# A change to a kernel

A Trainium2 kernel in raw Bass. Each change is traced through the code before it is run; then its result is given, and at the end why.

## The inputs

The reference program's inputs, by name, type and shape:

~~~text
L0_attn_x: float32 [4, 1024, 512]
L0_attn_qkv_w: float32 [1536, 512]
L0_attn_qkv_norm_w: float32 [512]
L0_attn_proj_w: float32 [512, 512]
L0_attn_proj_norm_w: float32 [512]
L0_attn_norm_w: float32 [512]
L0_attn_s: float32 [16]
L0_ffn_w_gate: float32 [2048, 512]
L0_ffn_w_up: float32 [2048, 512]
L0_ffn_w_down: float32 [512, 2048]
~~~

## The kernel

This version passes the check below. Parts that the changes do not touch are left out, as marked.

~~~python
import numpy as np
import concourse.bass as bass
from concourse import mybir
F32, F16, U32, I32 = mybir.dt.float32, mybir.dt.float16, mybir.dt.uint32, mybir.dt.int32
ALU = mybir.AluOpType
ACT = mybir.ActivationFunctionType
AX = mybir.AxisListType
P = 128
D = 512
KT = D // P
HEADS, HD = 16, 32
HPG = P // HD
GROUPS = HEADS // HPG
BATCH, SEQ = 4, 1024
TOK = BATCH * SEQ
BLK = 512
TPB = BLK // P
BPB = SEQ // BLK
NBLK = TOK // BLK
HALF = 2 * P
HID = 2048
HT = HID // P
NQ = 4
HPQ = HT // NQ
STEPS = 2 * GROUPS
LN_EPS, RMS_EPS, OUT_EPS = 1e-5, float(np.finfo(np.float32).eps), 1e-6
MAGIC = 1.5 * 2.0 ** 23
LEAST = 1e-12
X_SCALE = 2.0 ** 10
H_SCALE = 2.0 ** 9
QKV_SCALE = 2.0 ** -4
SCORE_SCALE = 2.0 ** -20
QL_SCALE = 2.0 ** -24
OUT_UNIT = 2.0 ** 32
class Count:
    def __init__(self, nc, name, per, before=0):
        self.sem, self.per, self.before = nc.alloc_semaphore(name), per, before
    def at(self, blk, k):
        if isinstance(blk, int):
            return self.before + self.per * blk + k
        return blk * self.per + (self.before + k)
def schedule():
    tiles = [[(kind, h) for h in range(HPQ * q, HPQ * (q + 1)) for kind in ("G", "U")] for q in range(NQ)]
    down = [[("D", q, c) for c in range(TPB)] for q in range(NQ)]
    def mix(q):
        return [x for n in range(TPB) for x in (*tiles[q][2 * n:2 * n + 2], down[q - 1][n])]
    fill = iter(tiles[0] + mix(1) + mix(2) + tiles[3] + down[2] + down[3])
    def f(n=1):
        return [next(fill) for _ in range(n)]
    seq = [("V", 0), ("V", 1), ("Q", 0), ("K", 0)]
    for s in range(STEPS):
        after = s == GROUPS
# ... lines 53 to 64 left out
    seq += f() + [("PJ", 3)] + f() + [("TH", 2), ("TH", 3)] + f()
    assert not list(fill)
    return seq
SEQUENCE = schedule()
FIRST_TILES = [("ST", 0), ("TX", 0), ("TX", 1), ("TH", 0), ("TH", 1),
               ("ST", 1), ("TX", 2), ("TX", 3), ("TH", 2), ("TH", 3)]
Y_ADDS = [it for it in SEQUENCE if it[0] in ("D", "PJ")]
POOLED = [it for it in SEQUENCE if it[0] in ("V", "Q", "K", "KT", "KV", "ZT", "PJ", "TX", "TH", "D")]
N_SHARED = 4
assert len(POOLED) % N_SHARED == 0
def build(nc, x, qkv_t, proj_t, gate_t, up_t, down_t, qn_w, on_w, pn_w, s_row, s_part, out):
    def sb(name, shape, dt):
        return nc.alloc_sbuf_tensor(name, shape, dt)
    wg = [sb(f"wg_{n}", [P, KT, HID], F16) for n in ("hi", "lo")]
    wu = [sb(f"wu_{n}", [P, KT, HID], F16) for n in ("hi", "lo")]
    wd = [sb(f"wd_{n}", [P, HT, D], F16) for n in ("hi", "lo")]
    wq = sb("wq", [P, KT, 3 * D], F16)
    wp = sb("wp", [P, KT, D], F16)
    arena = sb("arena", [P, 8192], F32)
    gated = [[arena[:, 2048 * b + 1024 * n:2048 * b + 1024 * (n + 1)].bitcast(F16)
              .rearrange("p (t n) -> p t n", t=HPQ) for n in range(2)] for b in range(2)]
    y = arena[:, 4096:6144].rearrange("p (c n) -> p c n", c=TPB)
# ... lines 87 to 92 left out
    xin = sb("xin", [P, 2, D], F32)
# ... lines 94 to 100 left out
    state = sb("state", [P, 2, GROUPS, P], F32)
# ... lines 102 to 106 left out
    mask = sb("mask", [P, HEADS, P], F32)
    lam_q = sb("lam_q", [P, GROUPS, P], F32)
    lam_k = sb("lam_k", [P, GROUPS, P], F32)
    diag = sb("diag", [P, P], F32)
    qn_b = sb("qn_b", [P, D], F32)
    on2_b = sb("on2_b", [P, D], F32)
    op_b = sb("op_b", [P, D], F32)
    ident = sb("ident", [P, P], F32)
    sr = sb("sr", [P, HEADS], F32)
    sp = sb("sp", [P, GROUPS], F32)
    head = sb("head", [P, 5, HEADS], F32)
    part = sb("part", [P, 6, GROUPS], F32)
    pm = sb("pm", [P, 16], F32)
    am = sb("am", [P, 16], F32)
    p2 = sb("p2", [P, 16], F32)
    ip = sb("ip", [P, 16], F32)
    ws = sb("ws", [P, 16], F32)
    sgate = sb("sgate", [P, NQ], F32)
    cu = sb("cu", [P, NQ], F32)
    cd = sb("cd", [P, NQ], F32)
    beta = sb("beta", [P, 16], F32)
    st6 = sb("st6", [P, 2, 6], F32)
    idle = sb("idle", [P, 1], F32)
    mv = sb("mv", [P, 2, 2], F32)
    var_ab = sb("var_ab", [P, 3, 2], F32)
    rs = sb("rs", [P, 2, 2], F32)
    mhalf = sb("mhalf", [P, 4], F32)
    nrm = sb("nrm", [P, 5, 2], F32)
    banks = [nc.alloc_psum_tensor(f"bank{n}", [P, 512], F32) for n in range(8)]
    b_gate, b_up, b_sc, b_o = banks[0], banks[1], banks[2], banks[3]
    shared = banks[4:8]
    def bank_of(it):
        return shared[POOLED.index(it) % N_SHARED]
    C = lambda name, per, before=0: Count(nc, name, per, before)
# ... lines 141 to 146 left out
    ve = {k: C("dve_" + k, n, b) for k, n, b in (
        ("V", 4, 0), ("Q", 8, 1), ("K", 8, 1), ("KT", 8, 1), ("KVM", 8, 1), ("S1", 8, 0), ("S2", 8, 0),
        ("SM", 16, 1), ("SL", 16, 0), ("OUT", 8, 1), ("SUM", 4, 1), ("U", 2, 0), ("ZN", 4, 0), ("Z", 4, 1),
        ("Y", 20, 21), ("XN", 4, 4), ("H", 4, 4), ("TX", 4, 4), ("TH", 4, 4), ("VAR", 2, 2),
        ("GT", 16, 1), ("GL", 16, 1), ("CHAIN", 12, 12))}
    po = {k: C("pool_" + k, n, b) for k, n, b in (("RS", 2, 2), ("R", 2, 0))}
    ld_x = [C(f"ld_x{n}", 32, 32) for n in range(2)]
    ld_y, st_y = C("ld_y", 16), C("st_y", 64, 16)
    def sem(name):
        return nc.alloc_semaphore(name)
    ld_tab, ld_proj, ld_rows = sem("ld_tab"), sem("ld_proj"), sem("ld_rows")
    ld_qkv = [sem(f"ld_qkv{n}") for n in range(KT)]
    ld_piece = [sem(f"ld_piece{n}") for n in range(3)]
    s_ident, s_iota, s_set, s_exp, s_mask, s_tab = (sem(n) for n in (
        "ident", "iota", "set", "exp", "masked", "tables"))
    s_pro, s_sum, s_tern, s_red, s_all, s_scale, s_whi, s_wlo, s_ones, s_ffn = (sem(n) for n in (
        "pro_chain", "beta_sum", "ternary", "piece_max", "piece_allmax", "piece_scale", "piece_hi",
        "piece_lo", "beta_total", "ffn_ready"))
    pieces = [(kind, q) for q in range(NQ) for kind in ("gate", "up", "down")]
    dram = {"gate": gate_t, "up": up_t, "down": down_t}
    def slot(n):
        return arena[:, 2048 * (n % 3):2048 * (n % 3 + 1)].rearrange("p (k n) -> p k n", k=4)
    def piece_parts(n):
        kind, q = pieces[n]
        if kind == "down":
            return [w[:, HPQ * q:HPQ * (q + 1), :] for w in wd]
        return [w[:, :, 512 * q:512 * (q + 1)] for w in (wg if kind == "gate" else wu)]
    def shared_free(it, blk, executed):
        order = [i for i in POOLED if i in executed]
        n, at = order.index(it), bank_of(it)
        for back in range(1, len(order) + 1):
            other = order[n - back]
            if bank_of(other) is at:
                wrapped = n - back < 0
                break
        if wrapped and isinstance(blk, int):
            return None
        cnt, k = {"D": lambda: (ve["Y"], Y_ADDS.index(other) + 1), "PJ": lambda: (ve["Y"], Y_ADDS.index(other) + 1),
                  "ZT": lambda: (ve["Z"], other[1] + 1), "KV": lambda: (ve["KVM"], other[1] + 1),
                  }.get(other[0], lambda: (ve[other[0]], other[1] + 1))()
        return cnt.sem, cnt.at(blk, k - (cnt.per if wrapped else 0))
    def tensor_item(e, it, blk, executed):
        kind = it[0]
        if kind in ("NA", "NR", "ST"):
            return
        if kind in ("V", "Q", "K", "KT", "KV", "ZT", "PJ", "TX", "TH", "D"):
            free = shared_free(it, blk, executed)
            if free:
                e.wait_ge(*free)
            bank = bank_of(it)
        def products(dst, lhs, rhs, start=True, stop=True):
            for n, (a, b) in enumerate(zip(lhs, rhs)):
                last = e.matmul(dst, a, b, start=start and n == 0, stop=stop and n == len(lhs) - 1)
            return last
# ... lines 201 to 206 left out
        elif kind in ("Q", "K"):
# ... lines 208 to 219 left out
            last.then_inc(pe["KT"].sem, 1)
# ... lines 221 to 230 left out
            e.wait_ge(ve["KT"].sem, ve["KT"].at(blk, s + 1))
# ... lines 232 to 265 left out
        elif kind in ("TX", "TH"):
# ... lines 267 to 272 left out
        elif kind in ("G", "U"):
            h = it[1]
            if (kind, h) == ("G", 0):
                e.wait_ge(ve["TX"].sem, ve["TX"].at(blk, 0))
                e.wait_ge(s_ffn, NQ)
            t = slice(P * h, P * (h + 1))
            w, bank, free = (wg, b_gate, ac["SILU"]) if kind == "G" else (wu, b_up, ve["GT"])
            e.wait_ge(free.sem, free.at(blk, h))
            products(bank[:, :], [w[n][:, k, t] for k in range(KT) for n in (0, 0, 1)],
                     [xt[n][:, k, :] for k in range(KT) for n in (0, 1, 0)]).then_inc(pe[kind].sem, 1)
        elif kind == "D":
            _, q, c = it
            e.wait_ge(ve["GL"].sem, ve["GL"].at(blk, HPQ * (q + 1)))
            g, t = gated[q % 2], slice(P * c, P * (c + 1))
            products(bank[:, :], [g[n][:, i, t] for i in range(HPQ) for n in (0, 0, 1)],
                     [wd[n][:, HPQ * q + i, :] for i in range(HPQ) for n in (0, 1, 0)]).then_inc(pe["D"].sem, 1)
    def scalar_item(e, it, blk):
        kind = it[0]
# ... lines 291 to 304 left out
            e.wait_ge(pe["KT"].sem, pe["KT"].at(blk, it[1] + 1))
            e.activation(kt[0][:, :], bank_of(it)[:, 0:HALF], ACT.Copy).then_inc(ac["KT"].sem, 1)
# ... lines 307 to 321 left out
        elif kind in ("TX", "TH"):
# ... lines 323 to 330 left out
            e.wait_ge(pe["G"].sem, pe["G"].at(blk, h + 1))
            e.wait_ge(ve["GL"].sem, ve["GL"].at(blk, h))
# ... lines 333 to 336 left out
            e.wait_ge(ve["GT"].sem, ve["GT"].at(blk, h + 1))
            e.activation(gated[q % 2][0][:, h % HPQ, :], sg[:, :], ACT.Copy).then_inc(ac["GH"].sem, 1)
    chain = [0]
    def vector_item(e, it, blk):
        kind = it[0]
        def lo(dst, src, scale, hi, ready, k):
            e.wait_ge(ready.sem, ready.at(blk, k))
            if scale == 1.0:
                return e.tensor_tensor(dst, src, hi, ALU.subtract)
            return e.scalar_tensor_tensor(out=dst, in0=src, scalar=scale, in1=hi, op0=ALU.mult, op1=ALU.subtract)
        def link(ins):
            chain[0] += 1
            ins.then_inc(ve["CHAIN"].sem, 1)
            e.wait_ge(ve["CHAIN"].sem, ve["CHAIN"].at(blk, chain[0]))
# ... lines 351 to 374 left out
            lo(kt[1][:, :], bank_of(it)[:, 0:HALF], 1.0, kt[0][:, :], ac["KT"], s + 1).then_inc(ve["KT"].sem, 1)
# ... lines 376 to 394 left out
                                   in1=kvm[:, 1, :], op0=ALU.mult, op1=ALU.add).then_inc(ve["S2"].sem, 1)
# ... lines 396 to 417 left out
                                   op0=ALU.mult, op1=ALU.add).then_inc(ve["U"].sem, 1)
# ... lines 419 to 426 left out
        elif kind in ("PJ", "D"):
# ... lines 428 to 467 left out
            e.wait_ge(pe["U"].sem, pe["U"].at(blk, h + 1))
            e.wait_ge(ac["SILU"].sem, ac["SILU"].at(blk, h + 1))
            e.scalar_tensor_tensor(out=sg[:, :], in0=b_up[:, :], scalar=cu[:, q:q + 1], in1=sg[:, :],
                                   op0=ALU.mult, op1=ALU.mult).then_inc(ve["GT"].sem, 1)
            lo(gated[q % 2][1][:, h % HPQ, :], sg[:, :], 1.0, gated[q % 2][0][:, h % HPQ, :], ac["GH"], h + 1)\
                .then_inc(ve["GL"].sem, 1)
    def pool_item(e, it, blk):
        if it[0] == "ST":
            e.wait_ge(ve["VAR"].sem, ve["VAR"].at(blk, it[1] + 1))
            e.tensor_tensor(rs[:, :, :], var_ab[:, 0:2, :], mhalf[:, :].rearrange("p (a b) -> p a b", a=2), ALU.pow)\
                .then_inc(po["RS"].sem, 1)
        elif it[0] == "NR":
            e.wait_ge(ve["U"].sem, ve["U"].at(blk, it[1] + 1))
            e.tensor_tensor(nrm[:, 4, :], nrm[:, 3, :], mhalf[:, 0:2], ALU.pow).then_inc(po["R"].sem, 1)
    def load_x(e, blk, row, c):
        if not (isinstance(blk, int) and c < 2):
            e.wait_ge(pe["TH"].sem, pe["TH"].at(blk, c - 1))
        src = x[bass.ds(row + P * c, P), :] if not isinstance(row, int) else x[row + P * c:row + P * (c + 1), :]
        e.dma_start(xin[:, c % 2, :], src).then_inc(ld_x[c % 2].sem, 16)
    def blocks(e, body, batch=None):
        with e.Fori(0, BATCH) as b:
            if batch:
                batch()
            with e.Fori(0, BPB) as hb:
                body(b * BPB + hb)
    with nc.Block() as block:
        @block.sync
        def _(e):
            e.sem_inc(st_y.sem, st_y.before)
            for c in range(2):
                load_x(e, -1, 0, c)
            for c in range(KT):
                e.dma_start(arena[:, 1536 * c:1536 * (c + 1)], qkv_t[:, 1536 * c:1536 * (c + 1)]).then_inc(ld_qkv[c], 16)
            e.dma_start(arena[:, 6144:8192], proj_t).then_inc(ld_proj, 16)
            for c in range(2, TPB):
                load_x(e, -1, 0, c)
            for n, (kind, q) in enumerate(pieces):
                if n < 3:
                    e.wait_ge(s_tern, KT)
                else:
                    e.wait_ge(s_wlo, n - 2)
                e.dma_start(slot(n), dram[kind][q, :, :, :]).then_inc(ld_piece[n % 3], 16)
            e.wait_ge(s_wlo, len(pieces))
            def body(blk):
                e.wait_ge(st_y.sem, st_y.at(blk, 0))
                e.dma_start(y[:, :, :], x[bass.ds(blk * BLK, BLK), :].rearrange("(c p) n -> p c n", p=P))\
                    .then_inc(ld_y.sem, 16)
                ahead = (blk + 1) % NBLK * BLK
                for c in range(TPB):
                    load_x(e, blk, ahead, c)
                for c in range(TPB):
                    k = max(n for n, it in enumerate(Y_ADDS) if it[-1] == c) + 1
                    e.wait_ge(ve["Y"].sem, ve["Y"].at(blk, k))
                    e.dma_start(out[bass.ds(blk * BLK + P * c, P), :], y[:, c, :]).then_inc(st_y.sem, 16)
            blocks(e, body)
            e.wait_ge(st_y.sem, st_y.at(NBLK, 0))
        @block.gpsimd
        def _(e):
            e.memset(ident[:, :], 0.0).then_inc(s_ident, 1)
            e.wait_ge(s_ident, 1)
            e.affine_select(out=ident[:, :], in_=ident[:, :], compare_op=ALU.not_equal, fill=1.0, base=0,
                            pattern=[[-1, P]], channel_multiplier=1).then_inc(s_ident, 1)
            e.memset(mhalf[:, :], -0.5).then_inc(s_ident, 1)
            e.iota(sm[:, 0, :].bitcast(I32), [[1, P]], base=0, channel_multiplier=-1).then_inc(s_iota, 1)
            e.iota(sm[:, 1, :].bitcast(I32), [[1, P]], base=0, channel_multiplier=0).then_inc(s_iota, 1)
            e.wait_ge(s_ident, 3)
            for it in FIRST_TILES[:5]:
                pool_item(e, it, -1)
            e.wait_ge(s_exp, 1)
            e.affine_select(out=mask[:, :, :], in_=mask[:, :, :], compare_op=ALU.is_ge, fill=0.0, base=0,
                            pattern=[[0, HEADS], [1, P]], channel_multiplier=-1).then_inc(s_mask, 1)
            for it in FIRST_TILES[5:]:
                pool_item(e, it, -1)
            for n in range(len(pieces)):
                e.wait_ge(s_red, n + 1)
                e.partition_all_reduce(am[:, n:n + 1], pm[:, n:n + 1], P, bass.bass_isa.ReduceOp.max).then_inc(s_all, 1)
            def body(blk):
                for it in SEQUENCE:
                    pool_item(e, it, blk)
            blocks(e, body)
        @block.scalar
        def _(e):
            e.sem_inc(ac["SILU"].sem, ac["SILU"].before)
            for dst, src in ((sr[:, :], s_row.partition_broadcast(P)), (sp[:, :], s_part)):
                e.dma_start(dst, src).then_inc(ld_tab, 16)
            for dst, src in ((qn_b[:, :], qn_w), (on2_b[:, :], on_w), (op_b[:, :], pn_w)):
                e.dma_start(dst, src.partition_broadcast(P)).then_inc(ld_rows, 16)
            e.wait_ge(s_set, 2)
            for h in range(HEADS):
                last = e.activation(mask[:, h, :], ramp_diff, ACT.Exp, scale=head[:, 0, h:h + 1],
                                    bias=head[:, 1, h:h + 1])
            last.then_inc(s_exp, 1)
            for j in range(GROUPS):
                e.activation(lam_q[:, j, :], ramp, ACT.Exp, scale=part[:, 0, j:j + 1], bias=part[:, 1, j:j + 1])
                e.activation(lam_k[:, j, :], ramp_back, ACT.Exp, scale=part[:, 0, j:j + 1], bias=part[:, 2, j:j + 1])
            e.activation(head[:, 2, :], head[:, 1, :], ACT.Exp, scale=-1.0)
            e.activation(part[:, 4, :], part[:, 0, :], ACT.Exp, scale=float(P))
            e.activation(part[:, 5, :], part[:, 2, :], ACT.Exp, scale=-1.0).then_inc(s_exp, 1)
            for it in FIRST_TILES:
                scalar_item(e, it, -1)
            for n in range(len(pieces)):
                e.wait_ge(s_scale, n + 1)
                e.activation(piece_parts(n)[0], slot(n), ACT.Copy, scale=ws[:, n:n + 1]).then_inc(s_whi, 1)
            def body(blk):
                for it in SEQUENCE:
                    scalar_item(e, it, blk)
            blocks(e, body)
        @block.tensor
        def _(e):
            e.sem_inc(pe["ZT"].sem, pe["ZT"].before)
            e.wait_ge(s_ident, 2)
            for it in FIRST_TILES[:5]:
                tensor_item(e, it, -1, FIRST_TILES)
            for n in range(2):
                e.wait_ge(s_sum, n + 1)
                e.matmul(b_gate[:, n:n + 1] if n == 0 else b_up[:, 0:1], state[:, 0, 0, :], beta[:, n:n + 1],
                         start=True, stop=True).then_inc(s_ones, 1)
            for it in FIRST_TILES[5:]:
                tensor_item(e, it, -1, FIRST_TILES)
            e.wait_ge(s_tab, 1)
            def body(blk):
                for it in SEQUENCE:
                    tensor_item(e, it, blk, SEQUENCE)
            blocks(e, body)
        @block.vector
        def _(e):
            done = [0]
            def link(ins):
                done[0] += 1
                ins.then_inc(s_pro, 1)
                e.wait_ge(s_pro, done[0])
# ... lines 599 to 604 left out
                e.memset(diag[r, r], 1.0)
            for name in ("Q", "K", "KT", "KVM", "SM", "OUT", "SUM", "Z", "Y", "GT", "GL"):
                e.sem_inc(ve[name].sem, ve[name].before)
            e.wait_ge(ld_tab, 32)
            e.tensor_scalar(head[:, 0, :], sr[:, :], -1.0, None, ALU.mult)
            e.tensor_scalar(part[:, 0, :], sp[:, :], -1.0, None, ALU.mult)
            e.tensor_scalar(head[:, 1, :], sr[:, :], 0.0, float(P - 1), ALU.min, ALU.mult)
# ... lines 612 to 614 left out
            e.tensor_scalar(ramp_diff, sm[:, 0, :].bitcast(I32), 0.0, None, ALU.max)
            e.tensor_scalar(ramp_back, sm[:, 1, :].bitcast(I32), -1.0, float(P), ALU.mult, ALU.add)
            e.tensor_copy(ramp, sm[:, 1, :].bitcast(I32)).then_inc(s_set, 1)
            e.wait_ge(ld_rows, 48)
            e.tensor_reduce(am[:, 12:13], qn_b[:, :], axis=AX.X, op=ALU.max, apply_absolute_value=True)
            link(e.tensor_reduce(am[:, 13:14], op_b[:, :], axis=AX.X, op=ALU.max, apply_absolute_value=True))
            def power(a, b):
                link(e.tensor_scalar(am[:, a:b], am[:, a:b], LEAST, None, ALU.max))
                link(e.tensor_scalar(p2[:, a:b].bitcast(U32), am[:, a:b].bitcast(U32), 0x7F800000, None, ALU.bitwise_and))
                link(e.reciprocal(ip[:, a:b], p2[:, a:b]))
            power(12, 14)
            link(e.tensor_scalar(qn_b[:, :], qn_b[:, :], ip[:, 12:13], H_SCALE, ALU.mult, ALU.mult))
            for it in FIRST_TILES[:5]:
                vector_item(e, it, -1)
            link(e.tensor_tensor(op_b[:, :], op_b[:, :], on2_b[:, :], ALU.mult))
            e.tensor_scalar(op_b[:, :], op_b[:, :], ip[:, 13:14], H_SCALE, ALU.mult, ALU.mult)
            e.tensor_tensor(on2_b[:, :], on2_b[:, :], on2_b[:, :], ALU.mult)
            for c in range(KT):
                e.wait_ge(ld_qkv[c], 16)
                last = e.tensor_reduce(beta[:, 12 + c:13 + c], arena[:, 1536 * c:1536 * (c + 1)], axis=AX.X,
                                       op=ALU.add, apply_absolute_value=True)
            link(last)
            e.tensor_reduce(beta[:, 0:1], beta[:, 12:16], axis=AX.X, op=ALU.add).then_inc(s_sum, 1)
            e.wait_ge(ld_proj, 16)
            e.tensor_reduce(beta[:, 1:2], arena[:, 6144:8192], axis=AX.X, op=ALU.add,
                            apply_absolute_value=True).then_inc(s_sum, 1)
            e.wait_ge(s_ones, 2)
            link(e.tensor_scalar(beta[:, 2:3], b_gate[:, 0:1], 1.0 / (3 * D * D), 1e-5, ALU.mult, ALU.max))
            link(e.tensor_scalar(beta[:, 3:4], b_up[:, 0:1], 1.0 / (D * D), 1e-5, ALU.mult, ALU.max))
            link(e.reciprocal(beta[:, 4:6], beta[:, 2:4]))
            for a in range(KT + 1):
                lo_, hi_ = (1536 * a, 1536 * (a + 1)) if a < KT else (6144, 8192)
                w, sc = arena[:, lo_:hi_], beta[:, 4:5] if a < KT else beta[:, 5:6]
                dst = wq[:, a, :] if a < KT else wp[:, :, :].rearrange("p k n -> p (k n)")
                link(e.tensor_scalar(w, w, sc, MAGIC, ALU.mult, ALU.add))
                link(e.tensor_scalar(w, w, -MAGIC, 1.0, ALU.add, ALU.min))
                e.tensor_scalar(dst, w, -1.0, None, ALU.max).then_inc(s_tern, 1)
            link(e.tensor_scalar(beta[:, 6:7], beta[:, 2:3], p2[:, 12:13], 1.0 / H_SCALE, ALU.mult, ALU.mult))
            e.tensor_scalar(beta[:, 8:9], beta[:, 3:4], p2[:, 13:14], 1.0 / H_SCALE, ALU.mult, ALU.mult)
            link(e.tensor_scalar(beta[:, 7:8], beta[:, 6:7], beta[:, 6:7], OUT_UNIT * HD ** -0.5, ALU.mult, ALU.mult))
            e.wait_ge(s_exp, 2)
            link(e.tensor_scalar(head[:, 3, :], head[:, 2, :], beta[:, 6:7], beta[:, 7:8], ALU.mult, ALU.mult))
            e.tensor_scalar(lam_q[:, :, :], lam_q[:, :, :], QL_SCALE, None, ALU.mult)
            e.tensor_scalar(lam_k[:, :, :], lam_k[:, :, :], QKV_SCALE, None, ALU.mult)
            e.wait_ge(s_mask, 1)
            e.tensor_scalar(mask[:, :, :], mask[:, :, :], SCORE_SCALE, None, ALU.mult).then_inc(s_tab, 1)
            for it in FIRST_TILES[5:]:
                vector_item(e, it, -1)
            for n in range(len(pieces) + 1):
                if n < len(pieces):
                    e.wait_ge(ld_piece[n % 3], 16 * (n // 3 + 1))
                    e.tensor_reduce(pm[:, n:n + 1], slot(n), axis=AX.XY, op=ALU.max,
                                    apply_absolute_value=True).then_inc(s_red, 1)
                if n:
                    m = n - 1
                    e.wait_ge(s_all, m + 1)
                    power(m, m + 1)
                    e.tensor_scalar(ws[:, m:m + 1], ip[:, m:m + 1], 2.0 ** 14, None, ALU.mult).then_inc(s_scale, 1)
                    e.wait_ge(s_scale, m + 1)
                    hi_part, lo_part = piece_parts(m)
                    e.wait_ge(s_whi, m + 1)
                    e.scalar_tensor_tensor(out=lo_part, in0=slot(m), scalar=ws[:, m:m + 1], in1=hi_part,
                                           op0=ALU.mult, op1=ALU.subtract).then_inc(s_wlo, 1)
            for q in range(NQ):
                g, u, d = 3 * q, 3 * q + 1, 3 * q + 2
                last = e.tensor_scalar(sgate[:, q:q + 1], p2[:, g:g + 1], 2.0 ** -24, None, ALU.mult)
                if q == 0:
                    last.then_inc(ve["CHAIN"].sem, 2)
                e.tensor_scalar(cu[:, q:q + 1], ip[:, g:g + 1], 2.0 ** -29, None, ALU.mult)
                link(e.tensor_scalar(cd[:, q:q + 1], p2[:, g:g + 1], p2[:, u:u + 1], 2.0 ** -9, ALU.mult, ALU.mult))
                e.tensor_scalar(cd[:, q:q + 1], cd[:, q:q + 1], p2[:, d:d + 1], None, ALU.mult).then_inc(s_ffn, 1)
            e.wait_ge(s_ffn, NQ)
            def body(blk):
                chain[0] = 0
                for it in SEQUENCE:
                    vector_item(e, it, blk)
                assert chain[0] == ve["CHAIN"].per
            blocks(e, body, lambda: e.memset(state[:, 0, :, :], 0.0))
def kernel(L0_attn_x, L0_attn_qkv_w, L0_attn_qkv_norm_w, L0_attn_proj_w, L0_attn_proj_norm_w,
           L0_attn_norm_w, L0_attn_s, L0_ffn_w_gate, L0_ffn_w_up, L0_ffn_w_down):
    import concourse.bacc as bacc
    from concourse.bass_utils import run_bass_kernel_spmd
    def a(t):
        return np.asarray(t)
    hidden = lambda w: a(w).T.reshape(KT, P, NQ, HID // NQ).transpose(2, 1, 0, 3)
    arrays = {
        "x": a(L0_attn_x).reshape(TOK, D),
        "qkv_t": a(L0_attn_qkv_w).T.reshape(KT, P, 3 * D).transpose(1, 0, 2).reshape(P, KT * 3 * D),
        "proj_t": a(L0_attn_proj_w).T.reshape(KT, P, D).transpose(1, 0, 2).reshape(P, KT * D),
        "gate_t": hidden(L0_ffn_w_gate),
        "up_t": hidden(L0_ffn_w_up),
        "down_t": a(L0_ffn_w_down).T.reshape(NQ, HPQ, P, D).transpose(0, 2, 1, 3),
        "qn_w": a(L0_attn_qkv_norm_w), "on_w": a(L0_attn_norm_w), "pn_w": a(L0_attn_proj_norm_w),
        "s_row": a(L0_attn_s),
        "s_part": np.repeat(a(L0_attn_s).reshape(GROUPS, HPG).T, HD, axis=0),
    }
    arrays = {n: np.ascontiguousarray(t) for n, t in arrays.items()}
    nc = bacc.Bacc("TRN2", target_bir_lowering=False, num_devices=1)
    aps = [nc.dram_tensor(n, t.shape, mybir.dt.from_np(t.dtype), kind="ExternalInput").ap() for n, t in arrays.items()]
    out = nc.dram_tensor("out", (TOK, D), F32, kind="ExternalOutput").ap()
    build(nc, *aps, out)
    r = run_bass_kernel_spmd(nc, [arrays], core_ids=[0])
    return r.results[0]["out"].reshape(BATCH, SEQ, D)
~~~

## The check

Each version is built for the chip and then run in the instruction-level simulator with its race detector on. The run must end, and the outputs must be finite and agree with the reference within bounds. A version can fail by a data race, a semaphore race, a deadlock, NaN or inf, wrong values, a read of memory that it has not written, or a refusal by the build. The simulator fills memory that was never written with NaN and refuses most reads of bytes that still belong to an earlier tile. The race detector takes semaphore waits and drains, with what follows from them, as order. Queue order serves between TensorE's matmuls and transposes, except in the row-tile case below; on another engine it does not order a compute instruction's write after an earlier compute instruction's read, whatever the distance. It also counts as data races, when nothing orders them, two engines on one PSUM bank and 32-partition quadrant, reads included; two matmuls from different row tiles of one tiling mode into one bank and quadrant; and two Pool instructions in which different Q7 cores both read or both write the same 16 partitions, the cores being counted from each operand's start partition. A wait on an engine's compute instruction covers its earlier compute instructions. Most reads of SBUF or PSUM bytes last written under another tensor's name are refused, padding included.

## Change 1, to the kernel above

~~~diff
--- before.py
+++ after.py
@@ -23,6 +23,7 @@
 NQ = 4
 HPQ = HT // NQ
 STEPS = 2 * GROUPS
+SMALL = 276
 LN_EPS, RMS_EPS, OUT_EPS = 1e-5, float(np.finfo(np.float32).eps), 1e-6
 MAGIC = 1.5 * 2.0 ** 23
 LEAST = 1e-12
@@ -65,7 +66,31 @@
     seq += f() + [("PJ", 3)] + f() + [("TH", 2), ("TH", 3)] + f()
     assert not list(fill)
     return seq
+def with_weights(seq):
+    out, n = [], 0
+    parts = [("WA", 0)] + [x for i in range(len(PIECES)) for x in
+                           (("WB", i), *([("WA", i + 1)] if i + 1 < len(PIECES) else []), ("WC", i))]
+    early = parts.index(("WC", 1)) + 1
+    fills = 0
+    for it in seq:
+        if it == ("G", 0):
+            out += parts[:early]
+            n = early
+        if it[0] in ("G", "U", "D"):
+            fills += 1
+            want = min(len(parts), early + (fills * (len(parts) - early) + WEIGHT_FILLS - 1) // WEIGHT_FILLS)
+            out += parts[n:want]
+            n = max(n, want)
+        out.append(it)
+    for q in range(NQ):
+        for kind, it in (("gate", ("G", HPQ * q)), ("up", ("U", HPQ * q)), ("down", ("D", q, 0))):
+            assert out.index(("WC", PIECES.index((kind, q)))) < out.index(it), (kind, q)
+    return out
 SEQUENCE = schedule()
+PIECES = [("gate", 0), ("up", 0), ("gate", 1), ("up", 1), ("down", 0), ("gate", 2), ("up", 2), ("down", 1),
+          ("gate", 3), ("up", 3), ("down", 2), ("down", 3)]
+WEIGHT_FILLS = 36
+SEQUENCE_0 = with_weights(SEQUENCE)
 FIRST_TILES = [("ST", 0), ("TX", 0), ("TX", 1), ("TH", 0), ("TH", 1),
                ("ST", 1), ("TX", 2), ("TX", 3), ("TH", 2), ("TH", 3)]
 Y_ADDS = [it for it in SEQUENCE if it[0] in ("D", "PJ")]
@@ -80,6 +105,7 @@
     wd = [sb(f"wd_{n}", [P, HT, D], F16) for n in ("hi", "lo")]
     wq = sb("wq", [P, KT, 3 * D], F16)
     wp = sb("wp", [P, KT, D], F16)
+    stage = sb("stage", [P, 2, 4, 512], F32)
     arena = sb("arena", [P, 8192], F32)
     gated = [[arena[:, 2048 * b + 1024 * n:2048 * b + 1024 * (n + 1)].bitcast(F16)
               .rearrange("p (t n) -> p t n", t=HPQ) for n in range(2)] for b in range(2)]
@@ -112,26 +138,34 @@
     on2_b = sb("on2_b", [P, D], F32)
     op_b = sb("op_b", [P, D], F32)
     ident = sb("ident", [P, P], F32)
-    sr = sb("sr", [P, HEADS], F32)
-    sp = sb("sp", [P, GROUPS], F32)
-    head = sb("head", [P, 5, HEADS], F32)
-    part = sb("part", [P, 6, GROUPS], F32)
-    pm = sb("pm", [P, 16], F32)
-    am = sb("am", [P, 16], F32)
-    p2 = sb("p2", [P, 16], F32)
-    ip = sb("ip", [P, 16], F32)
-    ws = sb("ws", [P, 16], F32)
-    sgate = sb("sgate", [P, NQ], F32)
-    cu = sb("cu", [P, NQ], F32)
-    cd = sb("cd", [P, NQ], F32)
-    beta = sb("beta", [P, 16], F32)
-    st6 = sb("st6", [P, 2, 6], F32)
-    idle = sb("idle", [P, 1], F32)
-    mv = sb("mv", [P, 2, 2], F32)
-    var_ab = sb("var_ab", [P, 3, 2], F32)
-    rs = sb("rs", [P, 2, 2], F32)
-    mhalf = sb("mhalf", [P, 4], F32)
-    nrm = sb("nrm", [P, 5, 2], F32)
+    small, used = sb("small", [P, SMALL], F32), [0]
+    def table(*shape):
+        start = used[0]
+        used[0] += int(np.prod(shape))
+        assert used[0] <= SMALL
+        flat = small[:, start:used[0]]
+        return flat if len(shape) == 1 else flat.rearrange("p (a b) -> p a b", a=shape[0])
+    sr = table(HEADS)
+    sp = table(GROUPS)
+    head = table(4, HEADS)
+    part = table(6, GROUPS)
+    pm = table(16)
+    am = table(16)
+    p2 = table(16)
+    ip = table(16)
+    ws = table(16)
+    sgate = table(NQ)
+    cu = table(NQ)
+    cd = table(NQ)
+    keep = table(2, NBLK)
+    beta = table(16)
+    st6 = table(2, 6)
+    idle = table(1)
+    mv = table(2, 2)
+    var_ab = table(3, 2)
+    rs = table(2, 2)
+    mhalf = table(4)
+    nrm = table(5, 2)
     banks = [nc.alloc_psum_tensor(f"bank{n}", [P, 512], F32) for n in range(8)]
     b_gate, b_up, b_sc, b_o = banks[0], banks[1], banks[2], banks[3]
     shared = banks[4:8]
@@ -148,29 +182,31 @@
         ("V", 4, 0), ("Q", 8, 1), ("K", 8, 1), ("KT", 8, 1), ("KVM", 8, 1), ("S1", 8, 0), ("S2", 8, 0),
         ("SM", 16, 1), ("SL", 16, 0), ("OUT", 8, 1), ("SUM", 4, 1), ("U", 2, 0), ("ZN", 4, 0), ("Z", 4, 1),
         ("Y", 20, 21), ("XN", 4, 4), ("H", 4, 4), ("TX", 4, 4), ("TH", 4, 4), ("VAR", 2, 2),
-        ("GT", 16, 1), ("GL", 16, 1), ("CHAIN", 12, 12))}
+        ("GT", 16, 1), ("GL", 16, 1), ("CHAIN", 12, 12), ("KEEP", 1, 0))}
     po = {k: C("pool_" + k, n, b) for k, n, b in (("RS", 2, 2), ("R", 2, 0))}
     ld_x = [C(f"ld_x{n}", 32, 32) for n in range(2)]
     ld_y, st_y = C("ld_y", 16), C("st_y", 64, 16)
     def sem(name):
         return nc.alloc_semaphore(name)
-    ld_tab, ld_proj, ld_rows = sem("ld_tab"), sem("ld_proj"), sem("ld_rows")
+    ld_qn, ld_on = sem("ld_qn"), sem("ld_on")
+    ld_tab, ld_proj = sem("ld_tab"), sem("ld_proj")
     ld_qkv = [sem(f"ld_qkv{n}") for n in range(KT)]
-    ld_piece = [sem(f"ld_piece{n}") for n in range(3)]
+    ld_piece = [sem(f"ld_piece{n}") for n in range(2)]
     s_ident, s_iota, s_set, s_exp, s_mask, s_tab = (sem(n) for n in (
         "ident", "iota", "set", "exp", "masked", "tables"))
-    s_pro, s_sum, s_tern, s_red, s_all, s_scale, s_whi, s_wlo, s_ones, s_ffn = (sem(n) for n in (
+    s_pro, s_sum, s_tern, s_red, s_all, s_scale, s_whi, s_wlo, s_ones, s_abs, s_clip = (sem(n) for n in (
         "pro_chain", "beta_sum", "ternary", "piece_max", "piece_allmax", "piece_scale", "piece_hi",
-        "piece_lo", "beta_total", "ffn_ready"))
-    pieces = [(kind, q) for q in range(NQ) for kind in ("gate", "up", "down")]
+        "piece_lo", "beta_total", "beta_part", "clipped"))
     dram = {"gate": gate_t, "up": up_t, "down": down_t}
     def slot(n):
-        return arena[:, 2048 * (n % 3):2048 * (n % 3 + 1)].rearrange("p (k n) -> p k n", k=4)
+        return stage[:, n % 2, :, :]
     def piece_parts(n):
-        kind, q = pieces[n]
+        kind, q = PIECES[n]
         if kind == "down":
             return [w[:, HPQ * q:HPQ * (q + 1), :] for w in wd]
         return [w[:, :, 512 * q:512 * (q + 1)] for w in (wg if kind == "gate" else wu)]
+    def ahead(blk):
+        return isinstance(blk, int) and blk < 0
     def shared_free(it, blk, executed):
         order = [i for i in POOLED if i in executed]
         n, at = order.index(it), bank_of(it)
@@ -179,7 +215,7 @@
             if bank_of(other) is at:
                 wrapped = n - back < 0
                 break
-        if wrapped and isinstance(blk, int):
+        if wrapped and ahead(blk):
             return None
         cnt, k = {"D": lambda: (ve["Y"], Y_ADDS.index(other) + 1), "PJ": lambda: (ve["Y"], Y_ADDS.index(other) + 1),
                   "ZT": lambda: (ve["Z"], other[1] + 1), "KV": lambda: (ve["KVM"], other[1] + 1),
@@ -187,8 +223,6 @@
         return cnt.sem, cnt.at(blk, k - (cnt.per if wrapped else 0))
     def tensor_item(e, it, blk, executed):
         kind = it[0]
-        if kind in ("NA", "NR", "ST"):
-            return
         if kind in ("V", "Q", "K", "KT", "KV", "ZT", "PJ", "TX", "TH", "D"):
             free = shared_free(it, blk, executed)
             if free:
@@ -274,7 +308,8 @@
             h = it[1]
             if (kind, h) == ("G", 0):
                 e.wait_ge(ve["TX"].sem, ve["TX"].at(blk, 0))
-                e.wait_ge(s_ffn, NQ)
+            if h % HPQ == 0:
+                e.wait_ge(s_wlo, PIECES.index(("gate" if kind == "G" else "up", h // HPQ)) + 1)
             t = slice(P * h, P * (h + 1))
             w, bank, free = (wg, b_gate, ac["SILU"]) if kind == "G" else (wu, b_up, ve["GT"])
             e.wait_ge(free.sem, free.at(blk, h))
@@ -283,6 +318,8 @@
         elif kind == "D":
             _, q, c = it
             e.wait_ge(ve["GL"].sem, ve["GL"].at(blk, HPQ * (q + 1)))
+            if c == 0:
+                e.wait_ge(s_wlo, PIECES.index(("down", q)) + 1)
             g, t = gated[q % 2], slice(P * c, P * (c + 1))
             products(bank[:, :], [g[n][:, i, t] for i in range(HPQ) for n in (0, 0, 1)],
                      [wd[n][:, HPQ * q + i, :] for i in range(HPQ) for n in (0, 1, 0)]).then_inc(pe["D"].sem, 1)
@@ -479,46 +516,54 @@
         elif it[0] == "NR":
             e.wait_ge(ve["U"].sem, ve["U"].at(blk, it[1] + 1))
             e.tensor_tensor(nrm[:, 4, :], nrm[:, 3, :], mhalf[:, 0:2], ALU.pow).then_inc(po["R"].sem, 1)
+    def rows(start, n):
+        return slice(start, start + n) if isinstance(start, int) else bass.ds(start, n)
     def load_x(e, blk, row, c):
-        if not (isinstance(blk, int) and c < 2):
+        if not (ahead(blk) and c < 2):
             e.wait_ge(pe["TH"].sem, pe["TH"].at(blk, c - 1))
-        src = x[bass.ds(row + P * c, P), :] if not isinstance(row, int) else x[row + P * c:row + P * (c + 1), :]
-        e.dma_start(xin[:, c % 2, :], src).then_inc(ld_x[c % 2].sem, 16)
-    def blocks(e, body, batch=None):
-        with e.Fori(0, BATCH) as b:
-            if batch:
-                batch()
-            with e.Fori(0, BPB) as hb:
-                body(b * BPB + hb)
+        e.dma_start(xin[:, c % 2, :], x[rows(row + P * c, P), :]).then_inc(ld_x[c % 2].sem, 16)
+    def blocks(e, body, first=1):
+        for blk in range(first):
+            body(blk)
+        with e.Fori(first, NBLK) as blk:
+            body(blk)
     with nc.Block() as block:
         @block.sync
         def _(e):
             e.sem_inc(st_y.sem, st_y.before)
             for c in range(2):
                 load_x(e, -1, 0, c)
+            e.dma_start(qn_b[:, :], qn_w.partition_broadcast(P)).then_inc(ld_qn, 16)
             for c in range(KT):
                 e.dma_start(arena[:, 1536 * c:1536 * (c + 1)], qkv_t[:, 1536 * c:1536 * (c + 1)]).then_inc(ld_qkv[c], 16)
             e.dma_start(arena[:, 6144:8192], proj_t).then_inc(ld_proj, 16)
             for c in range(2, TPB):
                 load_x(e, -1, 0, c)
-            for n, (kind, q) in enumerate(pieces):
-                if n < 3:
+            e.dma_start(on2_b[:, :], on_w.partition_broadcast(P)).then_inc(ld_on, 16)
+            e.dma_start(op_b[:, :], pn_w.partition_broadcast(P)).then_inc(ld_on, 16)
+            def load_piece(n):
+                kind, q = PIECES[n]
+                if n >= 2:
+                    e.wait_ge(s_wlo, n - 1)
+                e.dma_start(slot(n), dram[kind][q, :, :, :]).then_inc(ld_piece[n % 2], 16)
+            for n in range(2):
+                load_piece(n)
+            def body(blk):
+                if isinstance(blk, int):
                     e.wait_ge(s_tern, KT)
-                else:
-                    e.wait_ge(s_wlo, n - 2)
-                e.dma_start(slot(n), dram[kind][q, :, :, :]).then_inc(ld_piece[n % 3], 16)
-            e.wait_ge(s_wlo, len(pieces))
-            def body(blk):
                 e.wait_ge(st_y.sem, st_y.at(blk, 0))
-                e.dma_start(y[:, :, :], x[bass.ds(blk * BLK, BLK), :].rearrange("(c p) n -> p c n", p=P))\
+                e.dma_start(y[:, :, :], x[rows(blk * BLK, BLK), :].rearrange("(c p) n -> p c n", p=P))\
                     .then_inc(ld_y.sem, 16)
-                ahead = (blk + 1) % NBLK * BLK
+                if isinstance(blk, int):
+                    for n in range(2, len(PIECES)):
+                        load_piece(n)
+                row = (blk + 1) % NBLK * BLK
                 for c in range(TPB):
-                    load_x(e, blk, ahead, c)
+                    load_x(e, blk, row, c)
                 for c in range(TPB):
                     k = max(n for n, it in enumerate(Y_ADDS) if it[-1] == c) + 1
                     e.wait_ge(ve["Y"].sem, ve["Y"].at(blk, k))
-                    e.dma_start(out[bass.ds(blk * BLK + P * c, P), :], y[:, c, :]).then_inc(st_y.sem, 16)
+                    e.dma_start(out[rows(blk * BLK + P * c, P), :], y[:, c, :]).then_inc(st_y.sem, 16)
             blocks(e, body)
             e.wait_ge(st_y.sem, st_y.at(NBLK, 0))
         @block.gpsimd
@@ -538,11 +583,13 @@
                             pattern=[[0, HEADS], [1, P]], channel_multiplier=-1).then_inc(s_mask, 1)
             for it in FIRST_TILES[5:]:
                 pool_item(e, it, -1)
-            for n in range(len(pieces)):
-                e.wait_ge(s_red, n + 1)
-                e.partition_all_reduce(am[:, n:n + 1], pm[:, n:n + 1], P, bass.bass_isa.ReduceOp.max).then_inc(s_all, 1)
             def body(blk):
-                for it in SEQUENCE:
+                for it in SEQUENCE_0 if isinstance(blk, int) else SEQUENCE:
+                    if it[0] == "WA":
+                        n = it[1]
+                        e.wait_ge(s_red, n + 1)
+                        e.partition_all_reduce(am[:, n:n + 1], pm[:, n:n + 1], P, bass.bass_isa.ReduceOp.max)\
+                            .then_inc(s_all, 1)
                     pool_item(e, it, blk)
             blocks(e, body)
         @block.scalar
@@ -550,8 +597,6 @@
             e.sem_inc(ac["SILU"].sem, ac["SILU"].before)
             for dst, src in ((sr[:, :], s_row.partition_broadcast(P)), (sp[:, :], s_part)):
                 e.dma_start(dst, src).then_inc(ld_tab, 16)
-            for dst, src in ((qn_b[:, :], qn_w), (on2_b[:, :], on_w), (op_b[:, :], pn_w)):
-                e.dma_start(dst, src.partition_broadcast(P)).then_inc(ld_rows, 16)
             e.wait_ge(s_set, 2)
             for h in range(HEADS):
                 last = e.activation(mask[:, h, :], ramp_diff, ACT.Exp, scale=head[:, 0, h:h + 1],
@@ -563,13 +608,32 @@
             e.activation(head[:, 2, :], head[:, 1, :], ACT.Exp, scale=-1.0)
             e.activation(part[:, 4, :], part[:, 0, :], ACT.Exp, scale=float(P))
             e.activation(part[:, 5, :], part[:, 2, :], ACT.Exp, scale=-1.0).then_inc(s_exp, 1)
-            for it in FIRST_TILES:
+            for it in FIRST_TILES[:5]:
                 scalar_item(e, it, -1)
-            for n in range(len(pieces)):
-                e.wait_ge(s_scale, n + 1)
-                e.activation(piece_parts(n)[0], slot(n), ACT.Copy, scale=ws[:, n:n + 1]).then_inc(s_whi, 1)
+            for c in range(KT + 1):
+                e.wait_ge(ld_qkv[c] if c < KT else ld_proj, 16)
+                a, n = (1536 * c, 1536) if c < KT else (6144, 2048)
+                dst = wq[:, c, :] if c < KT else wp[:, :, :].rearrange("p k n -> p (k n)")
+                e.activation(dst, arena[:, a:a + n], ACT.Abs, accum_out=beta[:, 12 + c:13 + c] if c < KT else beta[:, 1:2])\
+                    .then_inc(s_abs, 1)
+            e.wait_ge(s_exp, 2)
+            e.activation(lam_q[:, :, :], lam_q[:, :, :], ACT.Copy, scale=QL_SCALE)
+            e.activation(lam_k[:, :, :], lam_k[:, :, :], ACT.Copy, scale=QKV_SCALE)
+            e.wait_ge(s_mask, 1)
+            e.activation(mask[:, :, :], mask[:, :, :], ACT.Copy, scale=SCORE_SCALE).then_inc(s_tab, 1)
+            for c in range(KT + 1):
+                e.wait_ge(s_clip, c + 1)
+                a, n = (1536 * c, 1536) if c < KT else (6144, 2048)
+                dst = wq[:, c, :] if c < KT else wp[:, :, :].rearrange("p k n -> p (k n)")
+                e.activation(dst, arena[:, a:a + n], ACT.Copy, bias=-MAGIC).then_inc(s_tern, 1)
+            for it in FIRST_TILES[5:]:
+                scalar_item(e, it, -1)
             def body(blk):
-                for it in SEQUENCE:
+                for it in SEQUENCE_0 if isinstance(blk, int) else SEQUENCE:
+                    if it[0] == "WB":
+                        n = it[1]
+                        e.wait_ge(s_scale, n + 1)
+                        e.activation(piece_parts(n)[0], slot(n), ACT.Copy, scale=ws[:, n:n + 1]).then_inc(s_whi, 1)
                     scalar_item(e, it, blk)
             blocks(e, body)
         @block.tensor
@@ -579,16 +643,17 @@
             for it in FIRST_TILES[:5]:
                 tensor_item(e, it, -1, FIRST_TILES)
             for n in range(2):
-                e.wait_ge(s_sum, n + 1)
+                e.wait_ge(*((s_sum, 1) if n == 0 else (s_abs, KT + 1)))
                 e.matmul(b_gate[:, n:n + 1] if n == 0 else b_up[:, 0:1], state[:, 0, 0, :], beta[:, n:n + 1],
                          start=True, stop=True).then_inc(s_ones, 1)
             for it in FIRST_TILES[5:]:
                 tensor_item(e, it, -1, FIRST_TILES)
             e.wait_ge(s_tab, 1)
+            e.wait_ge(s_tern, KT + 1)
             def body(blk):
                 for it in SEQUENCE:
                     tensor_item(e, it, blk, SEQUENCE)
-            blocks(e, body)
+            blocks(e, body, first=0)
         @block.vector
         def _(e):
             done = [0]
@@ -605,6 +670,7 @@
                 e.memset(diag[r, r], 1.0)
             for name in ("Q", "K", "KT", "KVM", "SM", "OUT", "SUM", "Z", "Y", "GT", "GL"):
                 e.sem_inc(ve[name].sem, ve[name].before)
+            vector_item(e, FIRST_TILES[0], -1)
             e.wait_ge(ld_tab, 32)
             e.tensor_scalar(head[:, 0, :], sr[:, :], -1.0, None, ALU.mult)
             e.tensor_scalar(part[:, 0, :], sp[:, :], -1.0, None, ALU.mult)
@@ -615,81 +681,86 @@
             e.tensor_scalar(ramp_diff, sm[:, 0, :].bitcast(I32), 0.0, None, ALU.max)
             e.tensor_scalar(ramp_back, sm[:, 1, :].bitcast(I32), -1.0, float(P), ALU.mult, ALU.add)
             e.tensor_copy(ramp, sm[:, 1, :].bitcast(I32)).then_inc(s_set, 1)
-            e.wait_ge(ld_rows, 48)
-            e.tensor_reduce(am[:, 12:13], qn_b[:, :], axis=AX.X, op=ALU.max, apply_absolute_value=True)
-            link(e.tensor_reduce(am[:, 13:14], op_b[:, :], axis=AX.X, op=ALU.max, apply_absolute_value=True))
             def power(a, b):
                 link(e.tensor_scalar(am[:, a:b], am[:, a:b], LEAST, None, ALU.max))
                 link(e.tensor_scalar(p2[:, a:b].bitcast(U32), am[:, a:b].bitcast(U32), 0x7F800000, None, ALU.bitwise_and))
                 link(e.reciprocal(ip[:, a:b], p2[:, a:b]))
-            power(12, 14)
+            e.wait_ge(ld_qn, 16)
+            link(e.tensor_reduce(am[:, 12:13], qn_b[:, :], axis=AX.X, op=ALU.max, apply_absolute_value=True))
+            power(12, 13)
             link(e.tensor_scalar(qn_b[:, :], qn_b[:, :], ip[:, 12:13], H_SCALE, ALU.mult, ALU.mult))
-            for it in FIRST_TILES[:5]:
+            for it in FIRST_TILES[1:5]:
                 vector_item(e, it, -1)
-            link(e.tensor_tensor(op_b[:, :], op_b[:, :], on2_b[:, :], ALU.mult))
-            e.tensor_scalar(op_b[:, :], op_b[:, :], ip[:, 13:14], H_SCALE, ALU.mult, ALU.mult)
-            e.tensor_tensor(on2_b[:, :], on2_b[:, :], on2_b[:, :], ALU.mult)
-            for c in range(KT):
-                e.wait_ge(ld_qkv[c], 16)
-                last = e.tensor_reduce(beta[:, 12 + c:13 + c], arena[:, 1536 * c:1536 * (c + 1)], axis=AX.X,
-                                       op=ALU.add, apply_absolute_value=True)
-            link(last)
+            e.wait_ge(s_abs, KT)
             e.tensor_reduce(beta[:, 0:1], beta[:, 12:16], axis=AX.X, op=ALU.add).then_inc(s_sum, 1)
-            e.wait_ge(ld_proj, 16)
-            e.tensor_reduce(beta[:, 1:2], arena[:, 6144:8192], axis=AX.X, op=ALU.add,
-                            apply_absolute_value=True).then_inc(s_sum, 1)
             e.wait_ge(s_ones, 2)
             link(e.tensor_scalar(beta[:, 2:3], b_gate[:, 0:1], 1.0 / (3 * D * D), 1e-5, ALU.mult, ALU.max))
             link(e.tensor_scalar(beta[:, 3:4], b_up[:, 0:1], 1.0 / (D * D), 1e-5, ALU.mult, ALU.max))
             link(e.reciprocal(beta[:, 4:6], beta[:, 2:4]))
-            for a in range(KT + 1):
-                lo_, hi_ = (1536 * a, 1536 * (a + 1)) if a < KT else (6144, 8192)
-                w, sc = arena[:, lo_:hi_], beta[:, 4:5] if a < KT else beta[:, 5:6]
-                dst = wq[:, a, :] if a < KT else wp[:, :, :].rearrange("p k n -> p (k n)")
+            for c in range(KT + 1):
+                a, n = (1536 * c, 1536) if c < KT else (6144, 2048)
+                w, sc = arena[:, a:a + n], beta[:, 4:5] if c < KT else beta[:, 5:6]
                 link(e.tensor_scalar(w, w, sc, MAGIC, ALU.mult, ALU.add))
-                link(e.tensor_scalar(w, w, -MAGIC, 1.0, ALU.add, ALU.min))
-                e.tensor_scalar(dst, w, -1.0, None, ALU.max).then_inc(s_tern, 1)
+                e.tensor_scalar(w, w, MAGIC + 1.0, MAGIC - 1.0, ALU.min, ALU.max).then_inc(s_clip, 1)
+            for it in FIRST_TILES[5:]:
+                vector_item(e, it, -1)
+            e.sem_inc(ve["CHAIN"].sem, ve["CHAIN"].before - chain[0])
+            e.wait_ge(ld_on, 32)
+            link(e.tensor_reduce(am[:, 13:14], op_b[:, :], axis=AX.X, op=ALU.max, apply_absolute_value=True))
+            power(13, 14)
+            link(e.tensor_tensor(op_b[:, :], op_b[:, :], on2_b[:, :], ALU.mult))
+            e.tensor_scalar(op_b[:, :], op_b[:, :], ip[:, 13:14], H_SCALE, ALU.mult, ALU.mult)
+            e.tensor_tensor(on2_b[:, :], on2_b[:, :], on2_b[:, :], ALU.mult)
             link(e.tensor_scalar(beta[:, 6:7], beta[:, 2:3], p2[:, 12:13], 1.0 / H_SCALE, ALU.mult, ALU.mult))
             e.tensor_scalar(beta[:, 8:9], beta[:, 3:4], p2[:, 13:14], 1.0 / H_SCALE, ALU.mult, ALU.mult)
             link(e.tensor_scalar(beta[:, 7:8], beta[:, 6:7], beta[:, 6:7], OUT_UNIT * HD ** -0.5, ALU.mult, ALU.mult))
             e.wait_ge(s_exp, 2)
-            link(e.tensor_scalar(head[:, 3, :], head[:, 2, :], beta[:, 6:7], beta[:, 7:8], ALU.mult, ALU.mult))
-            e.tensor_scalar(lam_q[:, :, :], lam_q[:, :, :], QL_SCALE, None, ALU.mult)
-            e.tensor_scalar(lam_k[:, :, :], lam_k[:, :, :], QKV_SCALE, None, ALU.mult)
-            e.wait_ge(s_mask, 1)
-            e.tensor_scalar(mask[:, :, :], mask[:, :, :], SCORE_SCALE, None, ALU.mult).then_inc(s_tab, 1)
-            for it in FIRST_TILES[5:]:
-                vector_item(e, it, -1)
-            for n in range(len(pieces) + 1):
-                if n < len(pieces):
-                    e.wait_ge(ld_piece[n % 3], 16 * (n // 3 + 1))
+            e.tensor_scalar(head[:, 3, :], head[:, 2, :], beta[:, 6:7], beta[:, 7:8], ALU.mult, ALU.mult)
+            for n in range(NBLK):
+                bound = 0.0 if n % BPB == 0 else float(np.finfo(np.float32).max)
+                e.memset(keep[:, 0, n:n + 1], -bound)
+                e.memset(keep[:, 1, n:n + 1], bound)
+            link(e.memset(state[:, 0, :, :], 0.0))
+            def weights(it):
+                n = it[1]
+                kind, q = PIECES[n]
+                if it[0] == "WA":
+                    e.wait_ge(ld_piece[n % 2], 16 * (n // 2 + 1))
                     e.tensor_reduce(pm[:, n:n + 1], slot(n), axis=AX.XY, op=ALU.max,
                                     apply_absolute_value=True).then_inc(s_red, 1)
-                if n:
-                    m = n - 1
-                    e.wait_ge(s_all, m + 1)
-                    power(m, m + 1)
-                    e.tensor_scalar(ws[:, m:m + 1], ip[:, m:m + 1], 2.0 ** 14, None, ALU.mult).then_inc(s_scale, 1)
-                    e.wait_ge(s_scale, m + 1)
-                    hi_part, lo_part = piece_parts(m)
-                    e.wait_ge(s_whi, m + 1)
-                    e.scalar_tensor_tensor(out=lo_part, in0=slot(m), scalar=ws[:, m:m + 1], in1=hi_part,
+                elif it[0] == "WB":
+                    e.wait_ge(s_all, n + 1)
+                    power(n, n + 1)
+                    if kind == "gate":
+                        e.tensor_scalar(sgate[:, q:q + 1], p2[:, n:n + 1], 2.0 ** -24, None, ALU.mult)
+                        e.tensor_scalar(cu[:, q:q + 1], ip[:, n:n + 1], 2.0 ** -29, None, ALU.mult)
+                    if kind == "down":
+                        g, u = PIECES.index(("gate", q)), PIECES.index(("up", q))
+                        link(e.tensor_scalar(cd[:, q:q + 1], p2[:, g:g + 1], p2[:, u:u + 1], None, ALU.mult))
+                        e.tensor_scalar(cd[:, q:q + 1], cd[:, q:q + 1], p2[:, n:n + 1], 2.0 ** -9, ALU.mult, ALU.mult)
+                    e.tensor_scalar(ws[:, n:n + 1], ip[:, n:n + 1], 2.0 ** 14, None, ALU.mult).then_inc(s_scale, 1)
+                else:
+                    e.wait_ge(s_scale, n + 1)
+                    e.wait_ge(s_whi, n + 1)
+                    hi_part, lo_part = piece_parts(n)
+                    e.scalar_tensor_tensor(out=lo_part, in0=slot(n), scalar=ws[:, n:n + 1], in1=hi_part,
                                            op0=ALU.mult, op1=ALU.subtract).then_inc(s_wlo, 1)
-            for q in range(NQ):
-                g, u, d = 3 * q, 3 * q + 1, 3 * q + 2
-                last = e.tensor_scalar(sgate[:, q:q + 1], p2[:, g:g + 1], 2.0 ** -24, None, ALU.mult)
-                if q == 0:
-                    last.then_inc(ve["CHAIN"].sem, 2)
-                e.tensor_scalar(cu[:, q:q + 1], ip[:, g:g + 1], 2.0 ** -29, None, ALU.mult)
-                link(e.tensor_scalar(cd[:, q:q + 1], p2[:, g:g + 1], p2[:, u:u + 1], 2.0 ** -9, ALU.mult, ALU.mult))
-                e.tensor_scalar(cd[:, q:q + 1], cd[:, q:q + 1], p2[:, d:d + 1], None, ALU.mult).then_inc(s_ffn, 1)
-            e.wait_ge(s_ffn, NQ)
             def body(blk):
                 chain[0] = 0
-                for it in SEQUENCE:
-                    vector_item(e, it, blk)
+                if not isinstance(blk, int):
+                    e.wait_ge(ve["S2"].sem, ve["S2"].at(blk, 0))
+                    e.tensor_scalar(state[:, 0, :, :].rearrange("p j n -> p (j n)"),
+                                    state[:, 0, :, :].rearrange("p j n -> p (j n)"),
+                                    keep[:, 0, bass.ds(blk, 1)], keep[:, 1, bass.ds(blk, 1)], ALU.max, ALU.min)\
+                        .then_inc(ve["KEEP"].sem, 1)
+                    e.wait_ge(ve["KEEP"].sem, ve["KEEP"].at(blk, 1))
+                for it in SEQUENCE_0 if isinstance(blk, int) else SEQUENCE:
+                    if it[0] in ("WA", "WB", "WC"):
+                        weights(it)
+                    else:
+                        vector_item(e, it, blk)
                 assert chain[0] == ve["CHAIN"].per
-            blocks(e, body, lambda: e.memset(state[:, 0, :, :], 0.0))
+            blocks(e, body)
 def kernel(L0_attn_x, L0_attn_qkv_w, L0_attn_qkv_norm_w, L0_attn_proj_w, L0_attn_proj_norm_w,
            L0_attn_norm_w, L0_attn_s, L0_ffn_w_gate, L0_ffn_w_up, L0_ffn_w_down):
     import concourse.bacc as bacc
@@ -709,7 +780,7 @@
         "s_part": np.repeat(a(L0_attn_s).reshape(GROUPS, HPG).T, HD, axis=0),
     }
     arrays = {n: np.ascontiguousarray(t) for n, t in arrays.items()}
-    nc = bacc.Bacc("TRN2", target_bir_lowering=False, num_devices=1)
+    nc = bacc.Bacc("TRN2", target_bir_lowering=False, num_devices=1, dynamic_dma_scratch_size=64)
     aps = [nc.dram_tensor(n, t.shape, mybir.dt.from_np(t.dtype), kind="ExternalInput").ap() for n, t in arrays.items()]
     out = nc.dram_tensor("out", (TOK, D), F32, kind="ExternalOutput").ap()
     build(nc, *aps, out)
~~~

### Trace

1. The diff, in order.
- `SMALL = 276`, `PIECES`, `with_weights`, `SEQUENCE_0`: weight steps WA, WB and WC are woven into the first block's sequence.
- `stage` [P,2,4,512] F32 replaces the arena as piece slots (`n % 2`); the small tables become slices of `small`; `head` has 4 rows; `keep` is new.
- New counter `("KEEP", 1, 0)`; semaphores `ld_qn`, `ld_on`, `s_abs`, `s_clip` come in; `ld_rows` and `s_ffn` go; `ld_piece` shrinks to two.
- `shared_free` and `load_x` test `ahead(blk)`; G, U and D wait on `s_wlo`.
- `blocks` unrolls block 0, then `Fori(1, NBLK)`; tensor uses `first=0`.
- Sync moves loads; pool does the all-reduce inside the body; scalar takes the Abs sums, table scales and final ternary Copy; vector clips, sets `keep`, and applies it to `state` per block.
- `dynamic_dma_scratch_size=64`.

2. Does `small` overflow? 16+4+64+24 = 108; five tables of 16 make 188; three of 4 make 200; `keep` 216; `beta` 232; `st6` 244; `idle` 245; `mv` 249; `var_ab` 255; `rs` 259; `mhalf` 263; `nrm` 273. 273 ≤ 276 closes the assert. Visible uses of `head` stop at row 3. The SBUF total cannot be formed, because some allocations are left out.

3. Do the weight asserts hold? `parts` has 36 entries, WC i sits at 3+3i for i ≤ 10, WC 11 at 35, and `early` is 7. After f fills, 7 + ceil(29f/36) parts are out.
- G 4 is fill 9: 15 out, needs 10. U 4, fill 10: 16 out, needs 13. D(0,0), fill 11: 16 out, needs 16.
- G 8, fill 21: 24 out, needs 19. D(1,0), fill 23: 26 out, needs 25.
- G 12, fill 33: 34 out, needs 28. The rest is out by fill 36, before D(2,0) at fill 41.
All asserts hold.

4. Can the piece pipeline lock up or race? Piece n waits `e.wait_ge(s_wlo, n - 1)`, so WC n-2 has finished with that slot, and WC n-2 waited `s_whi`, which covers scalar's read. Vector reaches WA i+1 needing WC i-1, which precedes it. `ld_piece[n % 2]` waits 16·(n//2+1): for n = 0, 2, 10 that is 16, 32, 96, and two loads of one semaphore are separated by the `s_wlo` wait. Pool's WA, vector's WB, scalar's WB and vector's WC follow one shared order. Closed for the pieces.

5. Sync queues next-block `load_x` behind piece 11, which needs `s_wlo` ≥ 10, so WC 9, index 30, reached at fill 29. An ST placed before fill 29 would block vector on `ld_x`. The body of `schedule` is partly left out, so this stays open and carries no weight.

6. Is the ternary path ordered? Scalar's Abs increments `s_abs`; vector waits `s_abs` 4 before summing `beta[:, 12:16]`; tensor waits `s_sum` 1 and then `s_abs` 5; vector waits `s_ones` 2 before overwriting the arena. So vector's writes follow every Abs read. Clip to MAGIC±1 increments `s_clip`; scalar's Copy with bias -MAGIC follows and increments `s_tern`. Sync waits `s_tern` 4 before loading `y` over arena columns 4096 to 6143, which chunks 2 and 3 occupied. Tensor waits `s_tern` 5. The values are -1, 0, 1 as before, since MAGIC±1 are exact in fp32. Closed.

7. Do `cu`, `sgate` and `cd` reach their readers without `s_ffn`? They are written in WB ahead of `ws`, whose `s_scale` increment covers earlier vector instructions. Scalar waits `s_scale` in WB; vector waits it in WC. Closed by `e.wait_ge(s_scale, n + 1)`.

8. CHAIN: the old code added 2 to reach `before` 12, so the first tiles make 10 links; `before - chain[0]` is again 2. Block 0's first link waits 13. Closed.

9. Counts under the new loop. `at` for a register gives `blk * self.per + (self.before + k)`. Existing counters advance in block 0, so at blk = 1 they stand where the formula expects; for S2, per 8 and before 0, `at(1, 0)` is 8, met by block 0's eight increments. Does KEEP behave likewise? The body says:

`if not isinstance(blk, int):` then `... ALU.max, ALU.min).then_inc(ve["KEEP"].sem, 1)` then `e.wait_ge(ve["KEEP"].sem, ve["KEEP"].at(blk, 1))`.

Block 0 is a Python int, from `for blk in range(first)`, so it skips the increment. KEEP has per 1 and before 0.
- blk = 1: increment to 1; wait for 1·1 + 0 + 1 = 2.
- A middle trip, blk = 4, would hold 4 and wait for 5.
- blk = 7 would hold 7 and wait for 8.
The wait is one ahead at every trip.

10. Could something else supply the missing count? The prologue's `sem_inc` list names Q, K, KT, KVM, SM, OUT, SUM, Z, Y, GT and GL, not KEEP. KEEP is introduced by this diff, and no other added line increments it, so unchanged hidden lines cannot name it. Could the loop register count from 0? `with e.Fori(first, NBLK) as blk` with first 1 hands over 1, and sync uses the same value for row addresses `blk * BLK`; the S2 wait likewise assumes it. The next KEEP increment lies in trip 2 on the same vector queue, behind the stuck wait. Nothing frees it.

11. Remaining places. The clamp with `keep` ±max or ±0 gives finite values, and state reset falls on even blocks as BPB is 2. `keep` is set before `link(e.memset(state...))`, whose wait covers it. `state[:, 0]` as the ones operand is zeroed only after `s_ones` 2. Tensor's dropped early return falls through the kind tests harmlessly as far as printed.

12. Weighing: the KEEP wait is a certain stall on every schedule, at vector's start of block 1: vector stops, then tensor, scalar, pool and sync starve on its counts. The ST position in step 5 is only possible, and would give the same class. No race or build fault was established ahead of it. The forecast is that the run hangs after the first block.

Verdict before the run: it deadlocks (chance of passing: 3 in 100).

### Result

The version deadlocked.

~~~text
DeadlockException: Deadlock detected!
simulate(): machine quiescent with 9 timeline(s) still parked — deadlock:
  Core 0: DVE waits for an instruction of its own.
  The program has branches, so an instruction said to be still to come may never run.
  Core 0: DVE is stuck at I-4021 (FusedRegOps, just before kernel.py:383): dve_KEEP (Sem148) is 1 and must be >= 2. DVE I-3322 (TensorScalarPtr, kernel.py:752) adds 1 on each pass of its loop, and DVE is stuck in that loop at I-4021.
  Core 0: ACT is stuck at I-646 (Activation, kernel.py:347): dve_SM (Sem132) is 17 and must be >= 18. DVE I-3367 (TensorTensor, kernel.py:417) would add 1, but comes 13 instructions after I-4021, where DVE is stuck; 15 more instructions would add to it.
  Core 0: SP is stuck at I-4005 (FusedRegOps, just before kernel.py:524): pe_TH (Sem110) is 8 and must be >= 9. PE I-2330 (Matmult, kernel.py:305) adds 1 on each pass of its loop, and PE is stuck in that loop at I-1059; 3 more instructions would add to it.
  Core 0: PL is stuck at I-269 (TensorTensor, kernel.py:518): dve_U (Sem136) is 2 and must be >= 3. DVE I-3607 (TensorScalarPtr, kernel.py:454) would add 1, but comes 135 instructions after I-4021, where DVE is stuck; 1 more instruction would add to it.
  Core 0: PE is stuck at I-1059 (EventSemaphore,
~~~

## Trying a fix

Steps 9 and 10 found this: DVE sits at the wait on dve_KEEP, which is 1 and must be >= 2, in trip 1, because block 0 adds nothing. ACT, SP and PL then starve on dve_SM, pe_TH and dve_U; the printed message is cut at PE.

~~~diff
--- before.py
+++ after.py
@@ -754,5 +754,5 @@
                                     keep[:, 0, bass.ds(blk, 1)], keep[:, 1, bass.ds(blk, 1)], ALU.max, ALU.min)\
                         .then_inc(ve["KEEP"].sem, 1)
-                    e.wait_ge(ve["KEEP"].sem, ve["KEEP"].at(blk, 1))
+                    e.wait_ge(ve["KEEP"].sem, ve["KEEP"].at(blk, 0))
                 for it in SEQUENCE_0 if isinstance(blk, int) else SEQUENCE:
                     if it[0] in ("WA", "WB", "WC"):
~~~

With k = 0 the wait asks for blk, 1 to 7, which is the number of increments including the one just issued, so each trip waits for its own clamp and no more. The next increment follows the wait on the same queue. No space or other count changes. The remaining risk is a fault in blocks 1 to 7 that the stall hid, such as a race around `state` in lines left out. Chance of passing: 85 in 100.

The patched version passed the check.

The run bears out the cause and the forecast: all eight blocks finish, and the feared race around `state` did not appear. It is no proof for a chip, on which the patched version was not run. The patch cures the fault: the wait still covers the clamp of its own trip and gives up no part of the change. The printed code shows no other counter that block 0 skips.

## Why change 1 failed

A wait target formed from the loop index holds only if every earlier block, the peeled one included, added its share, or if an increment ahead of the loop, `before` or the wait's k makes up the difference. The rule comes from the arithmetic of `at`. Before the change, the `state` reset was a `memset` per batch with no counter, and no block was peeled. A chip would hang too: the Trainium skill's page on debugging hangs names unsatisfiable semaphore waits as a cause (not run).

The trace in hindsight. Steps 9 and 10 decided it, and both hold. Recounted: `small` totals 273, `early` is 7, `parts` has 36 entries, and the weight fills and the CHAIN gap of 2 agree. The first run settled step 5's doubt for block 0, since DVE got through that block into the loop; only block 0 loads pieces. Step 5 rested on left-out lines and said so; step 8's ten links rest on left-out lines and the old code's constant. One clause of step 12 is loose: it has sync starve on vector's counts, but the message parks SP on `pe_TH`, a count of PE.

To carry over. When a loop's first trip is peeled and skips an increment, recompute every wait target on that counter that is formed from the loop index: compare what `at` demands with the count that can be reached by then, `before` included.
